# A change to a kernel

A Trainium2 kernel in Tile. Each change is traced through the code before it is run; then its result is given, and at the end why.

## The inputs

From the reference program:

~~~python
kernel_name = 'mk_conv_attn_hybrid_d4_conv_nchw128_9806b4'
~~~

The reference program's inputs, by name, type and shape:

~~~text
x: float32 [4, 128, 64, 64]
L0_conv_w_value: float32 [128, 128]
L0_conv_b_value: float32 [128]
L0_conv_w_off: float32 [128, 256]
L0_conv_b_off: float32 [256]
L0_conv_w_out: float32 [128, 128]
L0_conv_b_out: float32 [128]
L0_conv_bn_gamma: float32 [128]
L0_conv_bn_beta: float32 [128]
L0_conv_bn_mean: float32 [128]
L0_conv_bn_var: float32 [128]
L1_conv_lin1_w: float32 [128, 128]
L1_conv_lin1_b: float32 [128]
L1_conv_dw_w: float32 [128, 1, 3, 3]
L1_conv_dw_b: float32 [128]
L1_conv_fc_in_w: float32 [128, 32]
L1_conv_mam_in_w: float32 [2, 32, 257]
L1_conv_mam_conv_w: float32 [2, 192, 4]
L1_conv_mam_conv_b: float32 [2, 192]
L1_conv_mam_dt_bias: float32 [2, 1]
L1_conv_mam_A_log: float32 [2, 1]
L1_conv_mam_D: float32 [2, 1]
L1_conv_mam_norm_w: float32 [2, 64]
L1_conv_mam_out_w: float32 [2, 64, 32]
L1_conv_fc_out_w: float32 [32, 128]
L1_conv_bn_g: float32 [128]
L1_conv_bn_b: float32 [128]
L1_conv_conv4_w: float32 [128, 128]
L1_conv_conv4_b: float32 [128]
L2_attn_theta_attn: float32 [8]
L2_attn_phi_ffn: float32 [8]
L2_attn_w1: float32 [2048, 8]
L2_attn_b1: float32 [2048]
L2_attn_w2: float32 [128, 2048]
L2_attn_b2: float32 [128]
L2_attn_gamma1: float32 [128]
L2_attn_beta1: float32 [128]
L2_attn_gamma2: float32 [128]
L2_attn_beta2: float32 [128]
L2_ffn_router_w: float32 [128, 8]
L2_ffn_router_b: float32 [8]
L2_ffn_expert_w: float32 [8, 128, 128]
L2_ffn_expert_b: float32 [8, 128]
L3_attn_W1: float32 [256, 16]
L3_attn_b1: float32 [16]
L3_attn_w2: float32 [16, 1]
L3_attn_b2: float32 [1]
L3_ffn_router_w: float32 [128, 8]
L3_ffn_router_b: float32 [8]
L3_ffn_expert_w: float32 [8, 128, 128]
L3_ffn_expert_b: float32 [8, 128]
~~~

## The kernel

This version passes the check below. Parts that the changes do not touch are left out, as marked.

~~~python
from contextlib import ExitStack
import concourse.bass as bass
import concourse.tile as tile
from concourse import mybir
from concourse.masks import make_identity
from concourse._compat import with_exitstack
F32 = mybir.dt.float32
I32 = mybir.dt.int32
AF = mybir.ActivationFunctionType
ALU = mybir.AluOpType
AX = mybir.AxisListType
PSUM = bass.MemoryType.PSUM
DRAM = bass.MemoryType.DRAM
P = 128
NB = 4
HW = 64
L = HW * HW
# ... lines 18 to 52 left out
ENDED = mybir.DependencyInfo(mybir.DependencyClass.Sync, mybir.DependencyReason.DATA)
# ... lines 54 to 63 left out
class Kernel:
    def __init__(self, ctx, tc, ins, out):
        self.tc, self.nc, self.ins, self.out = tc, tc.nc, ins, out
        nc = self.nc
        self.const = ctx.enter_context(tc.tile_pool(name="const", bufs=1))
        self.X = self.const.tile([P, NB * L], F32, name="X")
        self.cols = self.const.tile([P, NCOLS], F32, name="cols")
        self.rows = self.const.tile([P, NROWS], F32, name="rows")
        nc.scalar.dma_start(self.cols, ins["cols"])
        nc.scalar.dma_start(self.rows, ins["rows"].partition_broadcast(P))
        self.ident = self.const.tile([P, P], F32, name="ident")
        make_identity(nc, self.ident)
# ... lines 76 to 85 left out
    def load(self, pool, name, shape, view=None, eng=None):
        t = pool.tile(shape, F32, name=f"w_{name}")
        (eng or self.nc.scalar).dma_start(t, self.ins[name] if view is None else view)
        return t
    def layer0(self):
        tc, nc, X = self.tc, self.nc, self.X
        R, R2 = 1, 2
        W, W2 = 2 * R + 3, 2 * R2 + 3
        E = R2 + 1
        NR = HW // 2
        TG = 4
# ... lines 97 to 99 left out
        TW = HW + 2 * E
        NWO = P + NO * G
        with ExitStack() as outer:
            fp = outer.enter_context(tc.tile_pool(name="d0x", bufs=1))
            over = fp.tile([1, 1], I32, name="over")
            with ExitStack() as ctx:
                cp = ctx.enter_context(tc.tile_pool(name="d0c", bufs=1))
                sm = ctx.enter_context(tc.tile_pool(name="d0s", bufs=3))
                vp = ctx.enter_context(tc.tile_pool(name="d0v", bufs=1))
                wp = ctx.enter_context(tc.tile_pool(name="d0w", bufs=1))
                qp = ctx.enter_context(tc.tile_pool(name="d0q", bufs=2))
# ... lines 111 to 116 left out
                for n in range(NB):
                    for h in range(2):
                        s = slice(n * L + h * L // 2, n * L + (h + 1) * L // 2)
                        nc.sync.dma_start(X[:, s], self.ins["x"][n][:, h * L // 2:(h + 1) * L // 2])
# ... lines 121 to 179 left out
                for n in range(NB):
                    tab = dram.tile([TW, TW, P], F32, name=f"tab{n}")
                    tabs.append(tab)
                    side = (E * TW * P) // P
                    for x0 in (0, HW + E):
                        nc.scalar.dma_start(tab[x0:x0 + E].rearrange("x y c -> (x y c)")
                                            .rearrange("(p f) -> p f", p=P), zero[:, 0:side])
# ... lines 187 to 192 left out
                def statistics(n, nc):
                    xn = X[:, n * L:(n + 1) * L]
# ... lines 195 to 228 left out
                def stream(n, q):
                    xs = X[:, n * L:(n + 1) * L].rearrange("p (h t x) -> p t h x", h=2, t=NR)
# ... lines 231 to 235 left out
                def tents(om, m, r):
                    D = 2 * r + 1
# ... lines 238 to 240 left out
                    for d in range(-r, r + 1):
                        if abs(d) == r:
                            k = R2 + r - 1
                            nc.scalar.activation(tent[:, d + r, :], o, AF.Relu, bias=shift[:, k:k + 1],
                                                 scale=float(d // r))
                        else:
                            nc.scalar.activation(ab, o, AF.Abs, bias=shift[:, d + R2:d + R2 + 1])
                            nc.scalar.activation(tent[:, d + r, :], ab, AF.Relu, bias=self.ones[:, 0:1],
                                                 scale=-1.0)
                    return tent
                def weights(om, tent, wt, m, r):
                    D = 2 * r + 1
# ... lines 253 to 258 left out
                    def product(out, kx, d0, d1):
                        sh = [P, D, d1 - d0, C]
                        nc.vector.tensor_tensor(
                            out, tent[:, :, 9 * m + kx * C:9 * m + (kx + 1) * C].unsqueeze(2).to_broadcast(sh),
                            tent[:, d0:d1, kx * C:(kx + 1) * C].unsqueeze(1).to_broadcast(sh), ALU.mult)
                    def add(out, a, b):
                        nc.vector.tensor_tensor(out, a, b, ALU.add)
                    product(Q[:, :, 0:D, :], 0, 0, D)
                    product(Q[:, :, D:N, :], 2, D - 2, D)
                    yield
                    t0 = wp.tile([P, D, D, C], F32, name=f"t0{r}", tag="t0")
                    product(t0, 1, 0, D)
                    add(Q[:, :, 1:D + 1, :], Q[:, :, 1:D + 1, :], t0)
                    t1 = wp.tile([P, D, D - 2, C], F32, name=f"t1{r}", tag="t0")
                    product(t1, 2, 0, D - 2)
# ... lines 274 to 317 left out
                def flags(a):
                    n, q = which(a)
                    om, ts = staged[a][1], columns(n, q)
                    nc.vector.tensor_reduce(wide[:, ts], om[:, 0:18].rearrange("p j t g -> p t j g"),
                                            AX.XY, ALU.max, apply_absolute_value=True)
# ... lines 323 to 359 left out
                def exceptions(n):
# ... lines 361 to 394 left out
                    for u in range(W2):
                        nc.tensor.matmul(ps[:, 0:P], total[:, u, :], self.ident, start=(u == 0), stop=(u == W2 - 1))
# ... lines 397 to 429 left out
                def accumulate(i, s):
                    if s == 0:
                        sums[i] = pa.tile([P, TG * P], F32, name="acc")
                    for u in range(W):
                        nc.tensor.matmul(sums[i], self.ident, products[s][:, u, :],
                                         start=(s == 0 and u == 0), stop=(s == W - 1 and u == W - 1))
                def cast(i):
                    at_ = wp.tile([P, TG * P], F32, name="at_")
                    for k in range(TG):
                        ks = slice(k * P, (k + 1) * P)
                        nc.scalar.activation(at_[:, ks], sums[i][:, ks], AF.Copy,
                                             scale=fine[:, i * TG + k:i * TG + k + 1])
                    return at_
                def turn(i, at_):
                    pT = pt.tile([P, TG * P], F32, name="pT", tag="pt")
                    for k in range(TG):
                        nc.tensor.transpose(pT[:, k * P:(k + 1) * P], at_[:, k * P:(k + 1) * P], self.ident)
                    aT = qp.tile([P, TG * P], F32, name="aT", bufs=4)
                    nc.scalar.copy(aT, pT)
                    turned[i] = aT
                def spread(i, oh):
                    ps = pt.tile([P, TG * P], F32, name="poh", tag="pt")
                    for k in range(TG):
                        nc.tensor.transpose(ps[:, k * P:(k + 1) * P], oh[:, k, :], self.ident)
# ... lines 454 to 456 left out
                def finish(i, oT):
# ... lines 458 to 461 left out
                    nc.scalar.activation(sl, pO, AF.Silu, bias=bbi, scale=bsc)
# ... lines 463 to 467 left out
                ends = {}
                for n in range(NB):
                    for k, qs in ((4, (0, 1)), (5, (2, 3)), (6, (4,)), (7, (5,)), (8, (6, 7))):
                        ends.setdefault(n * NQS + k, []).extend(n * NQS + q for q in qs)
# ... lines 472 to 474 left out
                for r in range(-4, LAST_R + 1):
# ... lines 476 to 498 left out
                    fins = ends.get(r, [])
# ... lines 500 to 507 left out
                    for k in range(W):
# ... lines 509 to 523 left out
                        if stat is not None:
# ... lines 525 to 537 left out
                        if k == 1:
                            if at_ is not None:
                                turn(r - 1, at_)
                        if r > 0:
                            if held is not None:
# ... lines 543 to 547 left out
                        if k == TG - 1 and nxt is not None and nxt < NB * NQS:
# ... lines 549 to 556 left out
                        if extra is not None:
# ... lines 558 to 561 left out
                nc.vector.tensor_reduce(m[:, 0:1], wide, AX.X, ALU.max)
                ps = pr_.tile([P, 512], F32, name="psr")
                nc.tensor.matmul(ps[:, 0:NB], self.ones, cum[:, :, NQS], start=True, stop=True)
                nc.vector.tensor_reduce(m[:, 1:2], ps[:, 0:NB], AX.X, ALU.max)
# ... lines 566 to 569 left out
                nc.tensor.transpose(pm[0:1, 0:P], m[:, 0:1], self.ident)
                mm = cp.tile([1, 1], F32, name="mm")
                nc.vector.tensor_reduce(mm, pm[0:1, 0:P], AX.X, ALU.min)
# ... lines 573 to 576 left out
    def layer0_gather(self):
        tc, nc, X = self.tc, self.nc, self.X
        for n in range(NB):
            for h in range(2):
                s = slice(n * L + h * L // 2, n * L + (h + 1) * L // 2)
                nc.sync.dma_start(X[:, s], self.ins["x"][n][:, h * L // 2:(h + 1) * L // 2])
        with ExitStack() as ctx:
            cp = ctx.enter_context(tc.tile_pool(name="l0c", bufs=1))
            sm = ctx.enter_context(tc.tile_pool(name="l0s", bufs=2))
            qp = ctx.enter_context(tc.tile_pool(name="l0q", bufs=3))
# ... lines 587 to 591 left out
            pd = ctx.enter_context(tc.tile_pool(name="l0pd", bufs=1, space=PSUM))
# ... lines 593 to 640 left out
            for n in range(NB):
                xn = X[:, n * L:(n + 1) * L]
# ... lines 643 to 649 left out
                pg = pd.tile([P, 512], F32, name="pg", tag="pd")
# ... lines 651 to 656 left out
                pg2 = pd.tile([P, 512], F32, name="pg2", tag="pd")
# ... lines 658 to 670 left out
                    ps = pt.tile([P, 4, P], F32, name="ps", tag="pt")
# ... lines 672 to 684 left out
                for q in range(NT // TQ):
# ... lines 686 to 733 left out
                    for h in range(TQ // 4):
                        pT = pd.tile([P, 512], F32, name="pT", tag="pT")
                        for v in range(4):
# ... lines 737 to 747 left out
                            nc.vector.tensor_reduce(
                                acc, gt.rearrange("p (g m c) -> p g c m", g=G, c=CG), AX.X, ALU.add)
                            nc.tensor.transpose(pT[:, v * P:(v + 1) * P],
                                                acc.rearrange("p g c -> p (g c)"), self.ident)
                        aT = qp.tile([P, 512], F32, name="aT", bufs=2)
                        nc.scalar.copy(aT, pT)
                        pO = pd.tile([P, 512], F32, name="pO", tag="pd")
                        nc.tensor.matmul(pO, w_out, aT, start=True, stop=True)
                        sl = qp.tile([P, 512], F32, name="sl", bufs=2)
                        nc.scalar.activation(sl, pO, AF.Silu, bias=bbi, scale=bsc)
# ... lines 758 to 760 left out
    def layer1(self):
        tc, X = self.tc, self.X
# ... lines 763 to 766 left out
        with ExitStack() as ctx:
# ... lines 768 to 784 left out
            for t, name in ((taps, "taps4"), (out_wT, "out_wT"), (fc_out, "fc_out")):
                nc.scalar.dma_start(t, self.ins[name])
# ... lines 787 to 800 left out
            nc.scalar.activation(nA, self.row("A_log"), AF.Exp)
# ... lines 802 to 816 left out
            def lines(n, b):
# ... lines 818 to 829 left out
                for r, k in ([(0, 1), (1, 8)] if b == 0 else [(r0, r1 - r0)]):
                    ps = mm("pslin")
                    c = n * L + r * HW
                    nc.tensor.matmul(ps[:, 0:k * HW], lin1_w, X[:, c:c + k * HW], start=True, stop=True)
# ... lines 834 to 837 left out
            def conv(n, b, k):
                lp = lps[n, b]
                if k == 0:
                    co = gp.tile([P, 8, HW], F32, name="co")
                    cos[n, b] = co
                    nc.scalar.activation(co, lp[:, 0:8, 0:HW], AF.Copy, scale=dw[:, 0:1])
# ... lines 844 to 897 left out
            def turn_b(g):
                q = groups[g]
                ps = mm("psb")
                for j in range(GS):
                    nc.tensor.transpose(ps[:, j * P:(j + 1) * P], q.tm[:, j, 128:256], self.ident)
# ... lines 903 to 906 left out
            def lengths(g):
# ... lines 908 to 910 left out
                nc.scalar.activation(e, e, AF.Exp)
                nc.vector.tensor_scalar(w, e, 1.0, None, ALU.add)
                nc.scalar.activation(lg, w, AF.Ln)
# ... lines 914 to 932 left out
            def sums(g):
# ... lines 934 to 940 left out
                q.cs = small("cs")
                q.tot, q.wd = small("tot"), small("wd")
                nc.vector.tensor_copy(q.cs, ps[:, 0:8].rearrange("p (d j) -> p j d", d=2))
                nc.vector.tensor_copy(q.tot, ps[:, 8:16].rearrange("p (j d) -> p j d", d=2))
                nc.vector.tensor_sub(q.wd, q.tot, q.cs)
            def decays(g):
# ... lines 947 to 949 left out
                nc.scalar.activation(q.ecs, q.cs, AF.Exp)
                nc.scalar.activation(q.wd, q.wd, AF.Exp)
                for dr in range(2):
                    hs = slice(64 * dr, 64 * dr + 64)
                    nc.scalar.activation(q.et[hs, :], q.tot[hs, :, dr], AF.Exp)
# ... lines 955 to 963 left out
            def skips(g):
                q = groups[g]
                xv = q.tm[:, :, 0:128].rearrange("p j (d e) -> p j d e", d=2)
                for dr in range(2):
                    nc.scalar.activation(xv[:, :, dr, :], xv[:, :, dr, :], AF.Copy,
                                         scale=self.row("D")[:, dr:dr + 1])
            def masks(g):
                q = groups[g]
                q.lm = gp.tile([P, 2, GS, P], F32, name="lm")
                for dr in range(2):
# ... lines 974 to 976 left out
                    nc.scalar.activation(q.lm[:, dr].rearrange("p j t -> p (j t)"), ps, AF.Exp)
# ... lines 978 to 1033 left out
            def behind(n, p):
# ... lines 1035 to 1038 left out
                for k in range(2):
                    sq = gp.tile([P, 8, DI], F32, name="sq", tag="sq")
                    nc.gpsimd.tensor_tensor(sq, yk[k], yk[k], ALU.mult)
                    sqs.append(sq)
                yield
                for k in range(2):
                    nc.vector.tensor_reduce(ss[:, 8 * k:8 * k + 8], sqs[k], AX.X, ALU.add)
                yield
                nc.scalar.activation(ss, ss, AF.Ln, bias=self.eps5, scale=1.0 / DI)
                nc.scalar.activation(ss, ss, AF.Exp, scale=-0.5)
                yss = []
                for k in range(2):
# ... lines 1051 to 1053 left out
                    yss.append(ys)
                yield
                turned = []
                for k in range(2):
                    ysf = yss[k].rearrange("p c e -> p (c e)")
                    ps = mm("psyt")
                    for v in range(4):
                        nc.tensor.transpose(ps[:, v * P:(v + 1) * P], ysf[:, v * P:(v + 1) * P], self.ident)
                    yT = gp.tile([P, 512], F32, name="yT")
                    nc.scalar.copy(yT, ps)
                    turned.append(yT)
# ... lines 1065 to 1079 left out
            for G in range(-AHEAD, N + 1):
# ... lines 1081 to 1088 left out
                if G >= 1 and i >= NG // 2:
                    backs.append(behind(n, NG - 1 - i))
                if later:
                    dts = lengths(G + 2)
                for j in range(GS):
# ... lines 1094 to 1100 left out
                    if last is not None and j == 0:
                        co = cos[last]
                        nc.scalar.activation(co, co, AF.Silu, bias=self.col("dw_b"))
                    if j == 0 and (later or soon or last is not None):
                        nc.scalar.preload_act_table_set("natural_log_exp_and_others")
                    if now is not None and j == 0:
# ... lines 1107 to 1135 left out
                    if now is not None:
# ... lines 1137 to 1140 left out
                    if nxt is not None and j == 1:
                        lines(*nxt)
                    if last is not None and j == 2:
# ... lines 1144 to 1146 left out
                    for b in list(backs):
                        if next(b, b) is b:
# ... lines 1149 to 1167 left out
            def gate(k):
# ... lines 1169 to 1175 left out
                nc.vector.scalar_tensor_tensor(X[:, ks], g, 1.0, X[:, ks], ALU.add, ALU.mult)
            def to_tokens(k):
                ps = mm("psf")
                for v in range(4):
                    c = k * 512 + v * P
                    nc.tensor.transpose(ps[:, v * P:(v + 1) * P], X[:, c:c + P], self.ident)
                dst = X[:, k * 512:(k + 1) * 512]
# ... lines 1183 to 1191 left out
    def flip(self):
        tc, nc, X = self.tc, self.nc, self.X
        with ExitStack() as ctx:
            sp = ctx.enter_context(tc.tile_pool(name="flip", bufs=3))
            pp = ctx.enter_context(tc.tile_pool(name="flipp", bufs=4, space=PSUM))
            for k in range(NB * 8):
                ps = pp.tile([P, 512], F32, name="psf")
                for v in range(4):
                    c = k * 512 + v * P
                    nc.tensor.transpose(ps[:, v * P:(v + 1) * P], X[:, c:c + P], self.ident)
# ... lines 1202 to 1207 left out
    def ln_stats(self, pool, t, g, tag=""):
# ... lines 1209 to 1221 left out
        nc.scalar.activation(rstd, rstd, AF.Sqrt, bias=self.eps5, scale=1.0 / P)
# ... lines 1223 to 1229 left out
    def ln_scalar(self, pool, dst, t, g):
# ... lines 1231 to 1234 left out
        for k in range(g):
            nc.scalar.activation(dst[:, k, :], t[:, k, :], AF.Identity, bias=nmr[:, k:k + 1],
                                 scale=rstd[:, k:k + 1])
    def cos(self, pool, dst, src, shape, name):
# ... lines 1239 to 1245 left out
        nc.scalar.activation(dst, dst, AF.Sin, bias=self.halfpi, scale=-1.0)
    def layer2(self):
        tc, nc = self.tc, self.nc
        GT = 8
        T = self.X.rearrange("p (t c) -> p t c", c=P)
        with ExitStack() as ctx:
            cp = ctx.enter_context(tc.tile_pool(name="l2c", bufs=1))
            ap = ctx.enter_context(tc.tile_pool(name="l2a", bufs=2))
            sm = ctx.enter_context(tc.tile_pool(name="l2s", bufs=3))
# ... lines 1255 to 1261 left out
            w1v = self.ins["ffn_w1T"].rearrange("q (m k f) -> q m k f", k=NK, f=P)
# ... lines 1263 to 1297 left out
            def feed(g, x1, q8):
                for h in range(GT // 4):
                    pqt = pq.tile([P, 512], F32, name="pqt")
                    for v in range(4):
                        nc.tensor.transpose(pqt[:, v * P:(v + 1) * P],
                                            q8[:, 4 * h + v, :, :].rearrange("p k q -> p (k q)"), self.ident)
# ... lines 1304 to 1306 left out
                    def hidden(m):
                        phs = []
                        for k in range(NK):
# ... lines 1310 to 1312 left out
                            phs.append(phh)
                        hids = []
                        for k in range(NK):
# ... lines 1316 to 1321 left out
                            hids.append(hid)
# ... lines 1323 to 1336 left out
                    for v in range(4):
                        nc.tensor.transpose(ptt[:, v, :], ff[:, v * P:(v + 1) * P], self.ident)
# ... lines 1339 to 1351 left out
    def moe(self, layer):
        tc, nc = self.tc, self.nc
        GT = 16
        T = self.X.rearrange("p (t c) -> p t c", c=P)
        LAST = P - 1
        with ExitStack() as ctx:
            cp = ctx.enter_context(tc.tile_pool(name=f"m{layer}c", bufs=1))
            sm = ctx.enter_context(tc.tile_pool(name=f"m{layer}s", bufs=2))
            vp = ctx.enter_context(tc.tile_pool(name=f"m{layer}v", bufs=2))
# ... lines 1361 to 1367 left out
            nc.vector.tensor_copy(last, self.ident[:, LAST:P].to_broadcast([P, P]))
# ... lines 1369 to 1377 left out
            nc.scalar.dma_start(ew[LAST:P, :], self.ins[f"expert_b{layer}"].rearrange("e c -> (e c)").unsqueeze(0))
            nc.scalar.dma_start(rw[LAST:P, :], self.ins["rows"][ROW[f"router_b{layer}"]].unsqueeze(0))
            vs = [cp.tile([P, GT, P], F32, name=f"v{i}") for i in range(2)]
            for v in vs:
                nc.gpsimd.memset(v[:, :, LAST:P], 1.0)
# ... lines 1383 to 1389 left out
            def route(g):
# ... lines 1391 to 1394 left out
                nc.vector.scalar_tensor_tensor(nmr, mean, -1.0, rstd, ALU.mult, ALU.mult)
                for k in range(GT):
                    nc.scalar.activation(v[:, k, 0:LAST], t[:, k, 0:LAST], AF.Identity,
                                         bias=nmr[:, k:k + 1], scale=rstd[:, k:k + 1])
                vT = vp.tile([P, GT, P], F32, name="vT")
                for h in range(GT // 4):
                    ps = pv.tile([P, 512], F32, name="psv")
                    for k in range(4):
                        nc.tensor.transpose(ps[:, k * P:(k + 1) * P], v[:, 4 * h + k, :], self.ident)
                    nc.scalar.copy(vT[:, 4 * h:4 * h + 4, :].rearrange("p t c -> p (t c)"), ps)
                psl = pl.tile(sh, F32, name="psl")
                for k in range(GT):
                    nc.tensor.matmul(psl[:, k, :], vT[:, k, :], rw, start=True, stop=True)
                pr = sm.tile(sh, F32, name="pr")
                m = sm.tile([P, GT], F32, name="m")
                nc.vector.tensor_reduce(m, psl, AX.X, ALU.max)
                nc.vector.tensor_tensor(pr, psl, across(m), ALU.subtract)
                nc.scalar.activation(pr, pr, AF.Exp)
                nc.vector.tensor_reduce(m, pr, AX.X, ALU.add)
                nc.vector.reciprocal(m, m)
                nc.vector.tensor_tensor(pr, pr, across(m), ALU.mult)
                gate = sm.tile(sh, F32, name="gate")
                one = sm.tile(sh, F32, name="one")
                mx = sm.tile([P, 2, GT], F32, name="mx")
                rk = sm.tile([P, GT], F32, name="rk")
                for k in range(2):
                    nc.vector.tensor_reduce(mx[:, k, :], pr, AX.X, ALU.max)
                    nc.vector.tensor_tensor(one, pr, across(mx[:, k, :]), ALU.is_equal)
                    nc.vector.tensor_tensor(one, one, rank.unsqueeze(1).to_broadcast(sh), ALU.mult)
                    nc.vector.tensor_reduce(rk, one, AX.X, ALU.max)
                    nc.vector.tensor_tensor(one, one, across(rk), ALU.is_equal)
                    if k == 0:
                        nc.vector.scalar_tensor_tensor(pr, one, -2.0, pr, ALU.mult, ALU.add)
                        nc.vector.tensor_tensor(gate, one, across(mx[:, 0, :]), ALU.mult)
                    else:
                        nc.vector.tensor_tensor(one, one, across(mx[:, 1, :]), ALU.mult)
                        nc.vector.tensor_add(gate, gate, one)
                nc.vector.tensor_add(m, mx[:, 0, :], mx[:, 1, :])
                nc.vector.reciprocal(m, m)
                nc.vector.tensor_tensor(gate, gate, across(m), ALU.mult)
                return g, vT, gate
            def experts(g, vT, gate):
                for k in range(GT):
                    tk = T[:, g * GT + k, :]
                    pex = pe.tile([P, NE, P], F32, name="pex")
                    for h in range(2):
                        nc.tensor.matmul(pex[:, 4 * h:4 * h + 4, :], vT[:, k, :],
                                         ew[:, 512 * h:512 * (h + 1)], start=True, stop=True)
                    x = xp.tile([P, NE, P], F32, name="x", bufs=4)
                    nc.vector.tensor_tensor(x, pex, gate[:, k, :].unsqueeze(2).to_broadcast([P, NE, P]), ALU.mult)
                    if k % 4 == 3:
                        y = xp.tile([P, P], F32, name="y")
                        nc.vector.tensor_reduce(y, x.rearrange("p e c -> p c e"), AX.X, ALU.add)
                        nc.gpsimd.tensor_tensor(tk, tk, y, ALU.add)
                    else:
                        for w in (4, 2, 1):
                            nc.gpsimd.tensor_tensor(x[:, 0:w, :], x[:, 0:w, :], x[:, w:2 * w, :], ALU.add)
                        nc.gpsimd.tensor_tensor(tk, tk, x[:, 0, :], ALU.add)
            held = route(0)
            for g in range(1, NB * NT // GT):
                ahead = route(g)
                experts(*held)
                held = ahead
            experts(*held)
    def attention(self):
        tc, nc = self.tc, self.nc
        T = self.X.rearrange("p (t c) -> p t c", c=P)
        LAST = P - 1
        SETS = ((slice(0, 64), 0, 6), (slice(64, 96), 6, 11), (slice(96, 128), 11, 16))
        LIMIT = 4.0e8
        with ExitStack() as outer:
            dram = outer.enter_context(tc.tile_pool(name="a3d", bufs=1, space=DRAM))
            fp = outer.enter_context(tc.tile_pool(name="a3x", bufs=1))
            kept = dram.tile([P, NB * L], F32, name="kept")
            for n in range(NB):
                nc.sync.dma_start(kept[:, n * L:(n + 1) * L], self.X[:, n * L:(n + 1) * L])
            over = fp.tile([1, 1], I32, name="over")
            with ExitStack() as ctx:
                cp = ctx.enter_context(tc.tile_pool(name="r3c", bufs=1))
                pp = ctx.enter_context(tc.tile_pool(name="r3p", bufs=1, space=PSUM))
# ... lines 1475 to 1480 stand in the diff
                keep = cp.tile([P, P], F32, name="keep")
                nc.gpsimd.memset(keep, 1.0)
                nc.gpsimd.affine_select(out=keep, in_=keep, compare_op=ALU.is_gt, fill=0.0, base=0,
                                        pattern=[[1, P]], channel_multiplier=-1)
                wf = cp.tile([P, P], F32, name="wf")
                wg = cp.tile([P, P], F32, name="wg")
                cw = cp.tile([P, 1], F32, name="cw")
                sb = cp.tile([P, 1], F32, name="sb")
                with tc.tile_pool(name="r3m", bufs=1) as mp:
                    pi = mp.tile([P, 6], I32, name="pi")
                    bits = mp.tile([P, 6], F32, name="bits")
                    nc.gpsimd.iota(pi, pattern=[[0, 6]], base=0, channel_multiplier=1)
                    for k in range(6):
                        nc.vector.tensor_scalar(pi[:, k:k + 1], pi[:, k:k + 1], k, 1,
                                                ALU.arith_shift_right, ALU.bitwise_and)
                    nc.vector.tensor_copy(bits, pi)
                    has = mp.tile([P, 2, 16], F32, name="has")
                    nc.vector.memset(has, 0.0)
                    for hs, a0, a1 in SETS:
                        nc.vector.tensor_copy(has[hs, 0, a0:a1], bits[hs, 0:a1 - a0])
                        nc.vector.tensor_scalar(has[hs, 1, a0:a1], bits[hs, 0:a1 - a0], -1.0, 1.0,
                                                ALU.mult, ALU.add)
                    last = mp.tile([P, P], F32, name="last")
                    nc.vector.tensor_copy(last, self.ident[:, LAST:P].to_broadcast([P, P]))
                    wd = mp.tile([P, 2, 16], F32, name="wd")
                    ps = aux()
                    for k, w in enumerate((w1f, w1g)):
                        nc.tensor.matmul(ps[:, k * 16:(k + 1) * 16], last, w[:, 0:16], start=True, stop=True)
                        nc.vector.tensor_sub(wd[:, k, :], w[:, 0:16], ps[:, k * 16:(k + 1) * 16])
                    sel = mp.tile([16, 4, P], F32, name="sel")
                    ps = aux()
                    for k in range(4):
                        src = has[:, k, :] if k < 2 else wd[:, k - 2, :]
                        nc.tensor.transpose(ps[0:16, k * P:(k + 1) * P], src, self.ident)
                    nc.vector.tensor_copy(sel.rearrange("p k c -> p (k c)"), ps[0:16, :])
                    bl = mp.tile([16, P], F32, name="bl")
                    nc.vector.memset(bl, 0.0)
                    nc.vector.tensor_copy(bl[:, LAST:P], self.col("att_b1")[0:16, :])
                    nc.vector.tensor_add(sel[:, 3, :], sel[:, 3, :], bl)
                    w2 = w2z[0:16, 24:25]
                    ps = aux()
                    nc.tensor.matmul(ps[:, 0:P], sel[:, 2, :], sel[:, 0, :], start=True, stop=True)
                    nc.tensor.matmul(ps[:, P:2 * P], sel[:, 3, :], sel[:, 0, :], start=True, stop=True)
                    nc.tensor.matmul(ps[:, 2 * P:2 * P + 1], sel[:, 1, :], w2, start=True, stop=True)
                    nc.vector.tensor_copy(wf, ps[:, 0:P])
                    nc.vector.tensor_copy(wg, ps[:, P:2 * P])
                    nc.vector.tensor_copy(cw, ps[:, 2 * P:2 * P + 1])
                    ps = aux()
                    nc.tensor.matmul(ps[:, 0:1], self.ones[0:16, :], w2, start=True, stop=True)
                    nc.vector.tensor_add(sb, ps[:, 0:1], self.row("att_b2"))
                bp = ctx.enter_context(tc.tile_pool(name="r3b", bufs=1))
                sp = ctx.enter_context(tc.tile_pool(name="r3t", bufs=1))
                sm = ctx.enter_context(tc.tile_pool(name="r3s", bufs=2))
                rp = ctx.enter_context(tc.tile_pool(name="r3r", bufs=1))
                ep = ctx.enter_context(tc.tile_pool(name="r3e", bufs=3))
                stats = []
                for q in range(NB * NT // 8):
                    stats.append(self.ln_stats(sp, T[:, 8 * q:8 * q + 8, :], 8, q))
                tc.keep_in_program_order(nc.scalar.preload_act_table_set("natural_log_exp_and_others"))
                top = cp.tile([P, NB * 8, 2], F32, name="top")
                vs = [cp.tile([P, 4, P], F32, name=f"v_{q}") for q in range(8)]
                for v in vs:
                    nc.gpsimd.memset(v[:, :, LAST:P], 1.0)
                nc = InOrder(tc)
                pieces = {}
                def prepare(n, q):
                    v = vs[q]
                    for k in range(4):
                        t = n * NT + 4 * q + k
                        mean, rstd = stats[t // 8]
                        nc.vector.tensor_scalar(v[:, k, 0:LAST], T[:, t, 0:LAST], mean[:, t % 8:t % 8 + 1],
                                                rstd[:, t % 8:t % 8 + 1], ALU.subtract, ALU.mult)
# ... lines 1553 to 1568 stand in the diff
                    w = bp.tile([P, 512], F32, name=f"N_{q}")
                    nc.gpsimd.tensor_scalar(w, t, cw, None, ALU.mult)
                    out["N"] = w
                    pieces[n, q] = out
                    yield
                def products(block, side, again, before):
                    den = num = None
                    if block is not None:
                        n, ib, jt = block
                        lo = max(0, jt - 4 * ib)
                        cs = slice(lo * P, 512)
                        dv = D[:, side:side + 3, :]
                        den = pieces[n, ib]["F"], pieces[n, jt // 4]["G"], jt, cs, \
                            D[:, 3 * side, cs], [D[:, k, cs] for k in (1, 2)]
                    if before is not None:
                        n0, ib0, jt0, lo0, cs0, side0, r0 = before
                        n1 = pp.tile([P, 512], F32, name="num1")
                        n2 = pp.tile([P, 2, 512], F32, name="num2")
                        num = pieces[n0, ib0]["F"], pieces[n0, jt0 // 4]["N"], jt0, cs0, \
                            n1[:, cs0], [n2[:, k, cs0] for k in (0, 1)]
                    def product(x, out, row, start=True, stop=True):
                        f, g, t, c = x[0:4]
                        rows = slice(row, row + 32)
                        return nc.tensor.matmul(out, g[rows, t % 4 * P:(t % 4 + 1) * P], f[rows, c],
                                                start=start, stop=stop, skip_group_check=True)
                    between = nc.sync.nop()
                    leads, ends = [], []
# ... lines 1596 to 1611 stand in the diff
                        tc.add_manual_dep(between.ins, op.ins.name, ENDED, reason="one bank, other rows")
                    for op in ends:
                        tc.add_manual_dep(op.ins, between.ins.name, ENDED, reason="one bank, other rows")
# ... lines 1615 to 1621 stand in the diff
                        k1, k2 = 2 * side0, 1 - side0
                        nc.vector.tensor_mul(r0[:, k2:k2 + 2, cs0], r0[:, k2:k2 + 2, cs0], n2[:, :, cs0])
                        nc.vector.tensor_mul(r0[:, k1, cs0], r0[:, k1, cs0], num[4])
                        q = ep.tile([P, 512], F32, name="q", bufs=3)
                        nc.gpsimd.tensor_tensor(q[:, cs0], r0[:, k2, cs0], r0[:, k2 + 1, cs0], ALU.add)
                        nc.gpsimd.tensor_tensor(q[:, cs0], q[:, cs0], r0[:, k1, cs0], ALU.add)
                        out = n0, ib0, jt0, lo0, cs0, q
                    return held, out
                def power(n, ib, jt, lo, cs, q):
                    e = ep.tile([P, 512], F32, name="e")
                    nc.scalar.activation(e[:, cs], q[:, cs], AF.Exp, scale=-2.0, bias=sb)
                    if jt >= 4 * ib:
                        ds = slice(lo * P, (lo + 1) * P)
                        nc.vector.tensor_mul(e[:, ds], e[:, ds], keep)
                    return n, ib, jt, cs, e
                acc = [None]
                def weigh(n, ib, jt, cs, e):
                    if jt == 0:
                        acc[0] = pp.tile([P, 512], F32, name="acc")
                    a = acc[0]
                    nc.tensor.matmul(a[:, cs], pieces[n, jt // 4]["v"][:, jt % 4, :], e[:, cs],
                                     start=(jt == 0), stop=(jt == 4 * ib + 3), skip_group_check=True)
                    if jt < 4 * ib + 3:
                        return
                    aT = ep.tile([P, 512], F32, name="aT", bufs=1)
                    nc.vector.tensor_copy(aT, a)
                    return n, ib, aT
# ... lines 1649 to 1666 stand in the diff
                for _ in prepare(*order[0]):
                    pass
                later = [power, weigh, settle]
                LAG = 2 + len(later)
                waiting = [None, None]
                held = [None] * len(later)
                PARTS, ON_BANK = 5, (1, 2, 3)
                last = [0, False]
                def step(block, parts=()):
                    taken = held[-1] is not None or any(p in ON_BANK for p in parts)
                    side = int(last[0] == 0 and not taken and not last[1])
                    again = side == last[0]
                    last[:] = side, taken
                    new_held, new = products(block, side, again, waiting.pop())
                    waiting.insert(0, new_held)
                    for k in range(len(later)):
                        new, held[k] = (later[k](*held[k]) if held[k] is not None else None), new
                    for _ in parts:
                        next(ahead)
                for k, (n, ib) in enumerate(order):
                    ahead, done = (prepare(*order[k + 1]), 0) if k + 1 < len(order) else (None, PARTS)
                    rounds = 4 * ib + 4
                    first = 4 + LAG if ib == 7 else 0
                    for jt in range(rounds):
                        to = -(-PARTS * max(jt - first + 1, 0) // (rounds - first))
                        step((n, ib, jt), range(done, max(done, to)))
                        done = max(done, to)
                for k in range(LAG):
                    step(None)
                nc = self.nc
                m = cp.tile([P, 1], F32, name="m")
                nc.vector.tensor_reduce(m, top.rearrange("p a b -> p (a b)"), AX.X, ALU.max)
                ps = aux()
                nc.tensor.transpose(ps[0:1, 0:P], m, self.ident)
                mm = cp.tile([1, 1], F32, name="mm")
                nc.vector.tensor_reduce(mm, ps[0:1, 0:P], AX.X, ALU.max)
                nc.vector.tensor_scalar(mm, mm, LIMIT, -1.0, ALU.is_le, ALU.mult)
                nc.vector.tensor_scalar(over, mm, 1.0, None, ALU.add)
            flag = nc.values_load(over, skip_runtime_bounds_check_because="0 or 1, and only compared")
            with tc.If(flag > 0):
                for n in range(NB):
                    nc.sync.dma_start(self.X[:, n * L:(n + 1) * L], kept[:, n * L:(n + 1) * L])
                self.attention_tanh()
    def attention_tanh(self):
        tc, nc = self.tc, self.nc
        T = self.X.rearrange("p (t c) -> p t c", c=P)
        with ExitStack() as ctx:
            cp = ctx.enter_context(tc.tile_pool(name="a3c", bufs=1))
            bp = ctx.enter_context(tc.tile_pool(name="a3b", bufs=1))
            sm = ctx.enter_context(tc.tile_pool(name="a3s", bufs=2))
            hp = ctx.enter_context(tc.tile_pool(name="a3h", bufs=6))
            ep = ctx.enter_context(tc.tile_pool(name="a3e", bufs=3))
            pm = ctx.enter_context(tc.tile_pool(name="a3pm", bufs=1, space=PSUM))
            ps_ = ctx.enter_context(tc.tile_pool(name="a3ps", bufs=3, space=PSUM))
            po = ctx.enter_context(tc.tile_pool(name="a3po", bufs=1, space=PSUM))
            w1f = self.load(cp, "att_w1f", [P, P])
            w1g = self.load(cp, "att_w1g", [P, 8, P])
            w2z = self.load(cp, "att_w2z", [P, 56])
            keep = cp.tile([P, P], F32, name="keep")
            nc.gpsimd.memset(keep, 1.0)
            nc.gpsimd.affine_select(out=keep, in_=keep, compare_op=ALU.is_gt, fill=0.0, base=0,
                                    pattern=[[1, P]], channel_multiplier=-1)
            for n in range(NB):
                tn = T[:, n * NT:(n + 1) * NT, :]
                v1 = bp.tile([P, NT, P + 1], F32, name="v1")
                nc.gpsimd.memset(v1[:, :, P:P + 1], 1.0)
                vT = bp.tile([P, L], F32, name="vT")
                for q in range(4):
                    qs = slice(8 * q, 8 * q + 8)
                    self.ln(sm, v1[:, qs, 0:P], tn[:, qs, :], 8)
                for q in range(8):
                    ps = pm.tile([P, 512], F32, name="psx", tag="psx")
                    for k in range(4):
                        nc.tensor.transpose(ps[:, k * P:(k + 1) * P], v1[:, 4 * q + k, 0:P], self.ident)
                    nc.scalar.copy(vT[:, q * 512:(q + 1) * 512], ps)
                fr = bp.tile([P, L], F32, name="fr")
                for q in range(8):
                    ps = pm.tile([P, 512], F32, name="psx", tag="psx")
                    nc.tensor.matmul(ps, w1f, vT[:, q * 512:(q + 1) * 512], start=True, stop=True)
                    nc.vector.tensor_copy(fr[:, q * 512:(q + 1) * 512], ps)
                gb = bp.tile([P, L // 8], F32, name="gb")
                ps = pm.tile([P, 512], F32, name="psx", tag="psx")
                vT8 = vT.rearrange("p (m j) -> p j m", j=8)
# ... lines 1750 to 1752 left out
                for ib in range(8):
# ... lines 1754 to 1759 left out
                    for jt in range(4 * ib + 4):
                        lo = max(0, jt - 4 * ib)
                        cs = slice(lo * P, 512)
                        sc = ps_.tile([P, 512], F32, name="sc")
                        for r in range(4):
                            for c in range(4):
                                m = 16 * jt + 4 * c + r
                                th = hp.tile([P, 512], F32, name="th")
                                nc.scalar.activation(th[:, cs], fr[:, ib * 512 + lo * P:(ib + 1) * 512],
                                                     AF.Tanh, bias=gb[:, m:m + 1])
                                nc.tensor.matmul(sc[32 * c:32 * c + 32, cs], w2z[:, 24 - 8 * r:56 - 8 * r],
                                                 th[:, cs], start=(r == 0), stop=(r == 3))
                        if held is not None:
                            weigh(*held)
                        e = ep.tile([P, 512], F32, name="e")
                        nc.scalar.activation(e[:, cs], sc[:, cs], AF.Exp, bias=self.row("att_b2"))
# ... lines 1776 to 1780 left out
                    for s in range(4):
                        den = sm.tile([P, 1], F32, name="den")
                        nc.vector.tensor_scalar(den, acc[s][:, P:P + 1], 1e-10, None, ALU.add)
                        nc.vector.reciprocal(den, den)
                        tt = tn[:, 4 * ib + s, :]
                        nc.vector.scalar_tensor_tensor(tt, acc[s][:, 0:P], den, tt, ALU.mult, ALU.add)
@with_exitstack
def tile_conv_attn_hybrid(ctx: ExitStack, tc: tile.TileContext, ins: dict, out: bass.AP):
    k = Kernel(ctx, tc, ins, out)
# ... lines 1790 to 1849 left out
def kernel(**inputs):
# ... lines 1851 to 1854 left out
    arrays, ins = {}, {}
    for name, a in _lay_out(_np, inputs).items():
        arrays[f"in_{name}_dram"] = a
        ins[name] = nc.dram_tensor(f"in_{name}_dram", a.shape, mybir.dt.from_np(a.dtype), kind="ExternalInput").ap()
    out = nc.dram_tensor("out_0_dram", (NB, P, L), F32, kind="ExternalOutput").ap()
    with tile.TileContext(nc) as tc:
        tile_conv_attn_hybrid(tc, ins, out)
    r = _run(nc, [arrays], core_ids=[0])
    return r.results[0]["out_0_dram"].reshape(NB, P, HW, HW)
~~~

## The check

Each version is built for the chip and then run in the instruction-level simulator with its race detector on. The run must end, and the outputs must be finite and agree with the reference within bounds. A version can fail by a data race, a semaphore race, a deadlock, NaN or inf, wrong values, a read of memory that it has not written, or a refusal by the build. The simulator fills memory that was never written with NaN and refuses most reads of bytes that still belong to an earlier tile. Tile gives a tile its slot at its first write; tiles of one tag take their slots in the order in which the code first writes them, while other ready work may be reordered; a deadlock over slots is found when the kernel is built.

## Change 1, to the kernel above

~~~diff
--- before.py
+++ after.py
@@ -1475,6 +1475,22 @@
                 D = pp.tile([P, 4, 512], F32, name="D")
                 def aux():
                     return D[:, 3, :]
+                logs = [None, None, None]
+                uses = []
+                def held_to(op, true, false):
+                    for a in true:
+                        tc.add_manual_dep(op.ins, a.ins.name, ENDED, reason="same bank")
+                    for a in false:
+                        if all(a is not b for b in true):
+                            tc.declare_no_dep(op.ins, a.ins, reason="other banks")
+                def some(*ops):
+                    return [a for a in ops if a is not None]
+                def first_set(op, side):
+                    held_to(op, some(logs[side]) + (uses if side else []), some(logs[2]) + uses)
+                def other_sets(op):
+                    held_to(op, some(logs[2]), uses)
+                def aside(op):
+                    held_to(op, some(logs[1]) + uses, some(logs[2]))
                 w1f = self.load(cp, "att_w1f", [P, P])
                 w1g = self.load(cp, "att_w1g", [P, P], view=self.ins["att_w1g"][:, 0, :])
                 w2z = self.load(cp, "att_w2z", [P, 56])
@@ -1553,16 +1569,16 @@
                     yield
                     pd = aux()
                     for k in range(4):
-                        nc.tensor.transpose(pd[:, k * P:(k + 1) * P], v[:, k, :], self.ident)
+                        aside(nc.tensor.transpose(pd[:, k * P:(k + 1) * P], v[:, k, :], self.ident))
                     vT = rp.tile([P, 512], F32, name="vT", bufs=1)
-                    nc.vector.tensor_copy(vT, pd)
+                    uses[:] = [nc.vector.tensor_copy(vT, pd)]
                     yield
                     out = {"v": v}
                     for k, (to, m) in enumerate((("F", wf), ("G", wg))):
                         ps = aux()
-                        nc.tensor.matmul(ps, m, vT, start=True, stop=True)
+                        aside(nc.tensor.matmul(ps, m, vT, start=True, stop=True))
                         t = bp.tile([P, 512], F32, name=f"{to}_{q}")
-                        nc.scalar.activation(t, ps, AF.Exp, scale=2.0)
+                        uses[:] = [nc.scalar.activation(t, ps, AF.Exp, scale=2.0)]
                         out[to] = t
                         yield
                         nc.vector.tensor_reduce(top[:, 8 * n + q, k:k + 1], t, AX.X, ALU.max)
@@ -1596,16 +1612,22 @@
                     for x, row in ((den, 0), (num, 32)):
                         if x is not None:
                             leads.append(product(x, x[4], row, stop=False))
+                            if x is den:
+                                first_set(leads[-1], side)
                     def ready(x):
                         if x is not None:
                             for k in range(2):
-                                product(x, x[5][k], 64 + 32 * k)
+                                op = product(x, x[5][k], 64 + 32 * k)
+                                if x is den:
+                                    other_sets(op)
                     ready(num)
                     if again:
                         ready(den)
                     for x, row in ((num, 0), (den, 32)):
                         if x is not None:
                             ends.append(product(x, x[4], row, start=False))
+                            if x is den:
+                                first_set(ends[-1], side)
                     if not again:
                         ready(den)
                     for op in leads:
@@ -1615,7 +1637,7 @@
                     held = out = None
                     if den is not None:
                         r = rp.tile([P, 3, 512], F32, name="r", bufs=4)
-                        nc.scalar.activation(r[:, :, cs], dv[:, :, cs], AF.Ln)
+                        logs[side] = logs[2] = nc.scalar.activation(r[:, :, cs], dv[:, :, cs], AF.Ln)
                         nc.scalar.activation(r[:, :, cs], r[:, :, cs], AF.Exp, scale=-1.0)
                         held = n, ib, jt, lo, cs, side, r
                     if num is not None:
@@ -1649,18 +1671,19 @@
                 def settle(n, ib, aT):
                     z = aux()
                     for s in range(4):
-                        nc.tensor.transpose(z[:, s * P:(s + 1) * P], aT[:, s * P:(s + 1) * P], self.ident)
+                        aside(nc.tensor.transpose(z[:, s * P:(s + 1) * P], aT[:, s * P:(s + 1) * P], self.ident))
                     z = z.rearrange("p (s c) -> p s c", c=P)
                     den = sm.tile([P, 4], F32, name="den")
-                    nc.vector.tensor_scalar(den, z[:, :, LAST], 1e-10, None, ALU.add)
+                    uses[:] = [nc.vector.tensor_scalar(den, z[:, :, LAST], 1e-10, None, ALU.add)]
                     nc.vector.reciprocal(den, den)
                     zl = sm.tile([P, 4], F32, name="zl")
-                    nc.vector.tensor_reduce(zl, z[:, :, 0:LAST], AX.X, ALU.add)
+                    uses.append(nc.vector.tensor_reduce(zl, z[:, :, 0:LAST], AX.X, ALU.add))
                     nc.vector.tensor_mul(zl, zl, den)
                     t0 = n * NT + 4 * ib
                     for s in range(4):
                         tt = T[:, t0 + s, 0:LAST]
-                        nc.vector.scalar_tensor_tensor(tt, z[:, s, 0:LAST], den[:, s:s + 1], tt, ALU.mult, ALU.add)
+                        uses.append(nc.vector.scalar_tensor_tensor(
+                            tt, z[:, s, 0:LAST], den[:, s:s + 1], tt, ALU.mult, ALU.add))
                     tl = T[:, t0:t0 + 4, LAST]
                     nc.vector.tensor_sub(tl, tl, zl)
                 order = [(n, q) for n in range(NB) for q in range(8)]
~~~

### Trace

1. The hunks in diff order.
   - Setup: adds `logs`, `uses`, and the helpers `held_to`, `some`, `first_set`, `other_sets`, `aside`. They add Sync edges or declare pairs free of any edge. No buffer changes.
   - `prepare`: the transposes and the F and G matmuls into `aux()` (bank 3 of `D`) go through `aside`. The `tensor_copy` and each Exp activation become `uses`.
   - `products`: the den lead and end go through `first_set`, and the two den products of `ready` through `other_sets`.
   - Ln: recorded in `logs[side]` and `logs[2]`.
   - `settle`: its transposes go through `aside`. Six vector reads of `z` become `uses`.

2. Which way do the new manual edges point? The passing code has `tc.add_manual_dep(op.ins, between.ins.name, ...)` for `ends` and `(between.ins, op.ins.name)` for `leads`. The intended order is leads, between, ends, so the first argument is the one that waits. `tc.add_manual_dep(op.ins, a.ins.name, ...)` makes the new matmul wait for the older reader, and an older instruction never waits for a newer one. The added edges close no cycle.

3. Bank map. `D` is [P, 4, 512] F32, so each index is 2048 bytes, one bank. Side 0 writes bank 0 (`3 * side`) and banks 1 and 2, and Ln reads 0:3. Side 1 writes banks 3, 1 and 2, and Ln reads 1:4. `aux()` is bank 3. With n1 (1), n2 (2) and acc (1) the total is 8 banks, as before.

4. Banks 1 and 2: does `other_sets` name their last reader? Every Ln with a den reads both, and `logs[2]` is always the newest Ln. Each den product waits for it. As to PSUM, `uses` read only bank 3, so those pairs share no bank.

5. Bank 0: `first_set` with side 0 waits for `logs[0]`, its last reader. If `logs[2]` is a side 1 Ln, it read banks 1 to 3, and dropping that pair loses nothing in PSUM.

6. Bank 3: `aside` waits for `logs[1]` and all of `uses`, and drops only a side 0 Ln, which reads banks 0 to 2. A side 1 lead waits for `logs[1]` and `uses`. Replacing `uses` in `prepare` is covered by a chain: the F matmul waits for the copy, F's Exp needs that matmul, and the G matmul waits for F's Exp. After `settle` the list holds six vector reads, and the next bank 3 writer waits for all of them. Can an aside land in a side 1 step? `taken` forces side 0 when `settle` is due or parts 1, 2 or 3 run, so it cannot. As far as PSUM goes, the scheme holds.

7. Row tiles in one bank: two TensorE writes from different row tiles into one bank need software order, according to the Trainium skill's PSUM page. Lead on row 0 and end on row 32 are still split by `between`, whose two loops are untouched.

8. Is a dropped pair tied by anything besides `D`? `declare_no_dep(op.ins, a.ins)` names two instructions, no tensor. The members of `uses` and what they write:
   - `nc.vector.tensor_copy(vT, pd)` writes `vT`, which no den product reads.
   - `settle` writes `den`, `zl` and `T`, which no den product reads.
   - `nc.scalar.activation(t, ps, AF.Exp, scale=2.0)` writes `t`, then `out[to] = t`, that is `pieces[...]["F"]` or `["G"]`.
   A den product is `nc.tensor.matmul(out, g[rows, ...], f[rows, c])` with f = F and g = G. It reads exactly what that Exp writes in SBUF.

9. First trip by hand. `for _ in prepare(*order[0])` runs to its end. The k = 1 pass leaves `uses = [Exp that writes G_0]`; then come a vector reduce and a GpSimd `tensor_scalar` for N, neither of which touches `uses`. Block k = 0 has ib = 0, rounds = 4, first = 0. At jt = 0, `to` = ceil(5 * 1 / 4) = 2, so parts are 0 and 1. Part 1 is in ON_BANK, so `taken` is True and side = 0.

10. That step's lead: `first_set(lead, 0)` has true = `some(logs[0])` = [], false = `some(logs[2]) + uses` = [Exp of G_0]. The loop calls `declare_no_dep(lead, Exp of G_0)`. The lead's operand is `G_0[0:32, 0:128]`. again is True (side 0 == last 0), so `ready(den)` follows: `other_sets` has true = [] and drops the same Exp for rows 64 and 96. The end on row 32 drops it too.

11. Does another wait cover the read of G_0? The lead also reads F_0, written by the earlier Exp, and that edge stays, but it orders only against an older ScalarE instruction. The G matmul sits before the lead on TensorE, and its completion precedes the Exp of G_0, the wrong direction. `num` is None. The end waits for `between`, which waits only for the leads. Bank 0 has no earlier reader. The next aside that waits for the Exp is issued in part 1, after these matmuls. `InOrder` is among the left-out lines; program order on each queue does not order TensorE behind ScalarE. Nothing printed orders the lead after the Exp.

12. A middle trip. Later blocks finish part 3 some steps before F and G are first read. `weigh` consumes `e` from later Exps on ScalarE, so TensorE often has waited past the Exp of G already, and `settle` may have replaced `uses`. Those trips can be covered; the first is not.

13. Legality: each `op` needs `.ins`, which `products` used already for matmul. Whether `declare_no_dep` keeps a read-after-write edge on another tensor of the pair, or rejects such a pair, is not printed, and the Trainium skill does not say.

14. The last trip: after the loop, `nc = self.nc` and the transpose of `m` into `aux()` has only its automatic edges to the last settle reads. None of them is dropped.

15. Weighing. PSUM bookkeeping closes at every bank. The open fault is in SBUF: the first den matmuls read G_0 while the only edge to the activation that writes it is declared away. That pair is unordered on every schedule, so the race detector should report it at the first attention step, before any value is compared. Stale or NaN values would be a later symptom. The doubt is whether the declaration is narrower than the instruction pair it names. The forecast is a data race.

Verdict before the run: it fails with a data race (chance of passing: 33 in 100).

### Result

The version failed with a data race.

~~~text
RaceCondition: Single-core race (core 0)
WRITE(G_0_52435) without proper synchronization with prior op READ(G_0_52435) which is PE instruction #5320, but this WRITE is only synchronized with PE instructions through #5319.
Prior Instruction I-52441 :  PE Matmult out=[dt.float32@D_52006_set:[[2048, 128], [1, 512]]] in=[dt.float32@F_0_52431_set:[[512, 32], [1, 512]], dt.float32@G_0_52435_set:[[512, 32], [1, 128]]] start_tensor_calc=True stop_tensor_calc=False tile_size=(32, 128) tile_position=(0, 0)  update:S[PE_49]++1
Current Instruction I-52436 : ACT Activation wait:S[PE_49]>=6831 out=[dt.float32@G_0_52435_set:[[512, 128], [1, 512]]] in=[dt.float32@D_52006_set+1536:[[2048, 128], [1, 512]], 0, 2, 0] func=ActivationFunctionType.Exp  update:S[Activation_49]++1
~~~

## Trying a fix

Steps 8 to 11 found this fault: I-52441, PE instruction #5320, is the row 0 lead reading G_0_52435; I-52436, the Exp writing it, is synchronized only through #5319. A repair must keep the pair's edge where a product reads that Exp's output, and drop only the others.

~~~diff
--- before.py
+++ after.py
@@ -1477,4 +1477,5 @@
                     return D[:, 3, :]
                 logs = [None, None, None]
+                reads = []
                 uses = []
                 def held_to(op, true, false):
@@ -1482,5 +1483,5 @@
                         tc.add_manual_dep(op.ins, a.ins.name, ENDED, reason="same bank")
                     for a in false:
-                        if all(a is not b for b in true):
+                        if all(a is not b for b in true + reads):
                             tc.declare_no_dep(op.ins, a.ins, reason="other banks")
                 def some(*ops):
@@ -1574,5 +1575,5 @@
                     uses[:] = [nc.vector.tensor_copy(vT, pd)]
                     yield
-                    out = {"v": v}
+                    out = {"v": v, "ops": []}
                     for k, (to, m) in enumerate((("F", wf), ("G", wg))):
                         ps = aux()
@@ -1580,4 +1581,5 @@
                         t = bp.tile([P, 512], F32, name=f"{to}_{q}")
                         uses[:] = [nc.scalar.activation(t, ps, AF.Exp, scale=2.0)]
+                        out["ops"].append(uses[0])
                         out[to] = t
                         yield
@@ -1595,4 +1597,5 @@
                         cs = slice(lo * P, 512)
                         dv = D[:, side:side + 3, :]
+                        reads[:] = pieces[n, ib]["ops"] + pieces[n, jt // 4]["ops"]
                         den = pieces[n, ib]["F"], pieces[n, jt // 4]["G"], jt, cs, \
                             D[:, 3 * side, cs], [D[:, k, cs] for k in (1, 2)]
~~~

Each den product now keeps its automatic edge to the Exps that wrote its F and G, in lead, end and `ready`, so the write of G_0 comes before all its readers. Exps of a block still being prepared stay droppable, as no den product reads them yet. No tile or bank is added, and the edges point to older instructions. The remaining risk is a second dropped order hidden by this early stop; the bank accounting makes that less likely. Chance of passing: 80 in 100.

The patched version passed the check.

The run confirms that the kept edge orders the Exp of `G_0` before its readers; the patched version was not run on a chip. The patch cures the fault, but it exempts slightly more than the pairs in which a den product reads an Exp's output. `reads` takes both Exps of each of the two pieces, while a product reads only `F` of the one and `G` of the other. At the first step of block (0, 1), for example, `uses` still holds the Exp that wrote `G_1`; the two den products of `ready` read `F_1` and `G_0`, yet their pair with that Exp is no longer declared free. The other declared pairs and the manual edges stay. The code shows no other place to mend: a logged Ln writes `r`, which no den product or aside reads.

## Why change 1 failed

`tc.declare_no_dep(op.ins, a.ins, ...)` names two instructions and drops Tile's own dependencies between them, the read-after-write edge in SBUF included. This rule comes from the message read with the code. Before the change, Tile's own dependency on `G_0` protected these matmuls. A chip would be harmed: the Trainium skill's overview says that engines run independently except through semaphores, so the matmul can read `G_0` before it is written.

The trace in hindsight. The forecast was right. Step 8 decided it by asking what each member of `uses` writes besides reading `D`; steps 9 to 11 found the exact lead, and all four hold.

Step 13's doubt is settled: the declaration drops the read-after-write edge on `G_0` as well. Step 11 rested partly on the left-out `InOrder`; the message shows that nothing there ordered the pair. Step 12's cover for later trips remains untested: the failing run stopped at the first report, and the patched version keeps the edge wherever a den product reads what the Exp wrote. The bank reasoning of steps 4 to 6 fits the patched version, which leaves those lists as they were and exempts only the pairs in `reads` from the declaration.

To carry over. Where a change declares that two instructions have no dependency because their PSUM banks differ, list every other operand of both: an instruction that reads the shared PSUM tile may write the SBUF tile that the other one reads.
